# A change to a kernel

A Trainium2 kernel in Tile for eight cores. Each change is traced through the code before it is run; then its result is given, and at the end why.

## The inputs

From the reference program:

~~~python
kernel_name = 'mk_flamingo_gated_d1_seqx_r8_35eb1a'
~~~

The reference program's inputs, by name, type and shape, before any split over the cores:

~~~text
x: bfloat16 [32, 128, 128]
ctx_1024: bfloat16 [32, 128, 128]
g_xattn: bfloat16 [1]
g_ffn: bfloat16 [1]
L0_ffn_in_proj_w: bfloat16 [384, 128]
L0_ffn_in_proj_b: bfloat16 [384]
L0_ffn_out_proj_w: bfloat16 [128, 128]
L0_ffn_out_proj_b: bfloat16 [128]
L0_ffn_gate_w: bfloat16 [8, 128]
L0_ffn_gate_b: bfloat16 [8]
L0_ffn_expert_w: bfloat16 [8, 128, 128]
L0_ffn_expert_b: bfloat16 [8, 128]
L0_ffn_ln1_w: bfloat16 [128]
L0_ffn_ln1_b: bfloat16 [128]
L0_ffn_ln2_w: bfloat16 [128]
L0_ffn_ln2_b: bfloat16 [128]
~~~

## The kernel

This version passes the check below. Lines that stand in the diff are not repeated here, as marked.

~~~python
import numpy as np
import ml_dtypes
import concourse.bass as bass
from concourse import mybir
AF = mybir.ActivationFunctionType
ALU = mybir.AluOpType
BF = mybir.dt.bfloat16
F32 = mybir.dt.float32
SCALE = 8.0 ** -0.5
EPS = 1e-5
def input_shard_spec():
    ax = ("core_a", "core_b", "hbm")
    return {"x": (ax, None, None), "ctx_1024": (ax, None, None)}
def _tables():
    t = np.arange(128)
    ident = np.eye(128)
    hm = ((t[:, None] // 8) % 4 == np.arange(4)[None, :]).astype(np.float64)
    head_mask = np.repeat(hm, 128, axis=1)
    mask = np.where(t[:, None] <= t[None, :], 0.0, -1e30)
    inv = 1.0 / 10000.0 ** (np.arange(0, 8, 2) / 8.0)
    ang = t[:, None] * inv[None, :]
    cos = np.tile(np.repeat(np.cos(ang), 2, axis=1), (1, 16))
    sin = np.tile(np.repeat(np.sin(ang), 2, axis=1) * np.tile([1.0, -1.0], 4)[None, :], (1, 16))
    cen = ident - 1.0 / 128.0
    tie = np.zeros((128, 8))
    tie[1] = -np.arange(8) * 2.0 ** -18
    a = np.concatenate([ident, head_mask], axis=1)
    b = np.concatenate([mask, cos, sin, cen, tie], axis=1)
    return a.astype(ml_dtypes.bfloat16), b.astype(ml_dtypes.bfloat16)
def bc(ap, axis, n):
    a = ap.unsqueeze(axis)
# ... lines 32 to 219 stand in the diff
        ln1f = sb([128, 2], F32, name="ln1f")
        wgi = sb([128, 136], name="wgi")
# ... lines 222 to 354 stand in the diff
~~~

## The check

Each version is built for the chip and then run in the instruction-level simulator with its race detector on. The run must end, and the outputs must be finite and agree with the reference within bounds. A version can fail by a data race, a semaphore race, a deadlock, NaN or inf, wrong values, a read of memory that it has not written, or a refusal by the build. The simulator fills memory that was never written with NaN and refuses most reads of bytes that still belong to an earlier tile. Tile gives a tile its slot at its first write; tiles of one tag take their slots in the order in which the code first writes them, while other ready work may be reordered; a deadlock over slots is found when the kernel is built. The race detector takes semaphore waits and drains, with what follows from them, as order. Queue order serves between TensorE's matmuls and transposes, except in the row-tile case below; on another engine it does not order a compute instruction's write after an earlier compute instruction's read, whatever the distance. It also counts as data races, when nothing orders them, two engines on one PSUM bank and 32-partition quadrant, reads included; two matmuls from different row tiles of one tiling mode into one bank and quadrant; and two Pool instructions in which different Q7 cores both read or both write the same 16 partitions, the cores being counted from each operand's start partition. A wait on an engine's compute instruction covers its earlier compute instructions. Most reads of SBUF or PSUM bytes last written under another tensor's name are refused, padding included.

## Change 1, to the kernel above

~~~diff
--- before.py
+++ after.py
@@ -32,188 +32,272 @@
     s = list(a.shape)
     s[axis] = n
     return a.to_broadcast(s)
+class Plan:
+    OUT = {"PE": 200, "ACT": 110, "DVE": 110, "POOL": 130}
+    OWN = {"PE": 0, "ACT": 60, "DVE": 130, "POOL": 105}
+    def __init__(self, banks):
+        self.ops, self.wr, self.rd, self.banks = [], {}, {}, banks
+        self.holds = {}
+    def src(self, key, t):
+        self.ops.append(dict(alt=[], t=t, fn=None, deps=[], bias=0, al=[], keys=[]))
+        self.wr.setdefault(key, []).append(len(self.ops) - 1)
+    def op(self, alt, fn, rd=(), wr=(), al=(), bias=0):
+        deps = sorted({d for k in rd for d in self.wr[k]})
+        i = len(self.ops)
+        for tag, key in al:
+            self.holds[key] = tag
+        self.ops.append(dict(alt=alt, t=0, fn=fn, deps=deps, bias=bias, al=list(al), keys=list(rd) + list(wr)))
+        for k in wr:
+            self.wr.setdefault(k, []).append(i)
+        return i
+    def emit(self):
+        ops, n = self.ops, len(self.ops)
+        users = [[] for _ in ops]
+        for i, o in enumerate(ops):
+            for d in o["deps"]:
+                users[d].append(i)
+        tail = [0] * n
+        for i in range(n - 1, -1, -1):
+            o = ops[i]
+            c = min((a[1] for a in o["alt"]), default=0)
+            tail[i] = c + 110 + max((tail[u] for u in users[i]), default=0)
+        prio = [tail[i] + ops[i]["bias"] for i in range(n)]
+        last = {}
+        for i, o in enumerate(ops):
+            for k in o["keys"]:
+                if k in self.holds:
+                    last.setdefault(k, set()).add(i)
+        free = dict(self.banks)
+        eng_t = {"PE": 0, "ACT": 0, "DVE": 0, "POOL": 0}
+        end, who, left = [None] * n, [None] * n, set(range(n))
+        order, t, busy = [], 0, []
+        release = []
+        for i in list(left):
+            if not ops[i]["alt"]:
+                end[i], who[i] = ops[i]["t"], "DMA"
+                left.discard(i)
+        def ready_at(i, e):
+            r = 0
+            for d in ops[i]["deps"]:
+                if end[d] is None:
+                    return None
+                w = who[d]
+                r = max(r, end[d] + (0 if w == "DMA" else self.OWN[e] if w == e else self.OUT[w]))
+            return r
+        while left:
+            for rel in [x for x in release if x[0] <= t]:
+                free[rel[1]] += 1
+                release.remove(rel)
+            best = None
+            nxt = []
+            for i in left:
+                for e, c in ops[i]["alt"]:
+                    r = ready_at(i, e)
+                    if r is None:
+                        break
+                    if eng_t[e] > t or r > t:
+                        nxt.append(max(eng_t[e], r))
+                        continue
+                    if any(free[tag] <= 0 for tag, _ in ops[i]["al"]):
+                        continue
+                    key = (prio[i], -c)
+                    if best is None or key > best[0]:
+                        best = (key, i, e, c)
+            if best is None:
+                nxt += [x[0] for x in release]
+                t = min(x for x in nxt if x > t)
+                continue
+            _, i, e, c = best
+            end[i], who[i] = t + c, e
+            eng_t[e] = t + c
+            left.discard(i)
+            order.append((t, i, e))
+            for tag, _ in ops[i]["al"]:
+                free[tag] -= 1
+            for k in ops[i]["keys"]:
+                if k in last and i in last[k]:
+                    last[k].discard(i)
+                    if not last[k]:
+                        release.append((end[i] + self.OUT[e], self.holds[k]))
+        self.total = max(x for x in end)
+        self.log = [(t, e, i) for t, i, e in order]
+        for t, i, e in order:
+            ops[i]["fn"](e)
 def kernel(tc, ins, outs):
     nc = tc.nc
     pe, act, dve, pool = nc.tensor, nc.scalar, nc.vector, nc.gpsimd
+    ENG = {"PE": pe, "ACT": act, "DVE": dve, "POOL": pool}
     out = outs[0]
     ta, tb = _tables()
     ta = nc.inline_tensor(ta, name="tab_a")
     tb = nc.inline_tensor(tb, name="tab_b")
     with (
         tc.tile_pool(name="cst", bufs=1) as cst,
-        tc.tile_pool(name="wk", bufs=2) as wk,
         tc.tile_pool(name="ps_sc", bufs=2, space=bass.MemoryType.PSUM) as ps_sc,
         tc.tile_pool(name="ps_pv", bufs=1, space=bass.MemoryType.PSUM) as ps_pv,
         tc.tile_pool(name="ps_mm", bufs=3, space=bass.MemoryType.PSUM) as ps_mm,
+        tc.manual_schedule(),
     ):
         def sb(shape, dt=BF, name=None):
             return cst.tile(shape, dt, name=name)
         def mm(n, dt=F32, name=None):
-            t = ps_mm.tile([128, 256 if dt == F32 else 512], dt, name=name, tag="mm")
+            t = ps_mm.tile([128, 512 if dt == F32 else 1024], dt, name=name, tag="mm")
             return t[:, 0:n]
         def mm3(k, dt=F32, name=None):
             return mm(128 * k, dt, name).rearrange("p (k q) -> p k q", k=k)
         x_r = ins["x"][:, :, :].rearrange("b s d -> s b d")
         x_sb = sb([128, 4, 128], name="x_sb")
+        t1 = sb([128, 640], name="t1")
+        c_sb = sb([128, 4, 128], name="c_sb")
+        gg = sb([128, 2], name="gg")
+        win = sb([128, 3, 128], name="win")
+        t2 = sb([128, 520], name="t2")
         nc.sync.dma_start(out=x_sb[:, 0:1], in_=x_r[:, 0:1])
-        t1 = sb([128, 640], name="t1")
         nc.scalar.dma_start(out=t1[:], in_=ta[:, :])
-        c_sb = sb([128, 4, 128], name="c_sb")
         nc.sync.dma_start(out=c_sb[:], in_=ins["ctx_1024"][:, :, :].rearrange("b s d -> s b d"))
         nc.sync.dma_start(out=x_sb[:, 1:4], in_=x_r[:, 1:4])
-        gg = sb([128, 2], name="gg")
         nc.sync.dma_start(out=gg[:, 0:1], in_=ins["g_xattn"][:].partition_broadcast(128))
         nc.sync.dma_start(out=gg[:, 1:2], in_=ins["g_ffn"][:].partition_broadcast(128))
-        win = sb([128, 3, 128], name="win")
         nc.sync.dma_start(out=win[:], in_=ins["L0_ffn_in_proj_w"][:, :].rearrange("(k o) i -> o k i", k=3))
-        t2 = sb([128, 520], name="t2")
         nc.sync.dma_start(out=t2[:], in_=tb[:, :])
         ident = t1[:, 0:128]
         hmask = t1[:, 128:640].rearrange("p (j q) -> p j q", j=4)
         mask, cos, sin, cen = (t2[:, 128 * i:128 * i + 128] for i in range(4))
         tie = t2[:, 512:520]
         ones = sb([128, 128], name="ones")
+        mhalf = sb([128, 4], F32, name="mhalf")
+        warm = sb([128, 1], F32, name="warm")
+        dve.memset(mhalf[:], -0.5)
         dve.memset(ones[:], 1.0)
-        mhalf = sb([128, 4], F32, name="mhalf")
-        dve.memset(mhalf[:], -0.5)
-        warm = sb([128, 1], F32, name="warm")
         act.activation(warm[:], mhalf[:, 0:1], AF.Exp)
         va1 = sb([128, 4, 16, 9], name="va1")
         va2 = sb([128, 4, 16, 9], name="va2")
-        pool.memset(va1[:, :, :, 8], 1.0)
-        pool.memset(va2[:, :, :, 8], 1.0)
         bqp = sb([128, 128], name="bqp")
-        pool.memset(bqp[:], 0.0)
         bop = sb([128, 128], name="bop")
-        pool.memset(bop[:], 0.0)
         cbp = sb([128, 128], name="cbp")
-        pool.memset(cbp[:], 0.0)
         gbp = sb([128, 8], name="gbp")
-        pool.memset(gbp[:], 0.0)
         wg = sb([128, 128], name="wg")
-        pool.memset(wg[:], 0.0)
         zb1 = sb([128, 256], name="zb1")
-        pool.memset(zb1[:], 0.0)
+        gt = sb([128, 4, 128], name="gt")
+        for z in (bqp, gbp, wg, cbp):
+            pool.memset(z[:], 0.0)
+        dve.memset(va1[:, :, :, 8], 1.0)
+        wo = sb([128, 128], name="wo")
+        bvo = sb([128, 2], name="bvo")
+        ln1 = sb([128, 2], name="ln1")
+        wex = sb([128, 8, 128], name="wex")
+        bex = sb([8, 128], name="bex")
+        ln2 = sb([128, 2, 128], name="ln2")
         nc.sync.dma_start(out=bqp[0:1, :], in_=ins["L0_ffn_in_proj_b"][0:128].unsqueeze(0))
-        wo = sb([128, 128], name="wo")
         nc.sync.dma_start(out=wo[:], in_=ins["L0_ffn_out_proj_w"][:, :])
-        bvo = sb([128, 2], name="bvo")
         nc.sync.dma_start(out=bvo[:, 0:1], in_=ins["L0_ffn_in_proj_b"][256:384].unsqueeze(1))
         nc.sync.dma_start(out=bvo[:, 1:2], in_=ins["L0_ffn_out_proj_b"][:].unsqueeze(1))
-        ln1 = sb([128, 2], name="ln1")
         nc.sync.dma_start(out=ln1[:, 0:1], in_=ins["L0_ffn_ln1_w"][:].unsqueeze(1))
         nc.sync.dma_start(out=ln1[:, 1:2], in_=ins["L0_ffn_ln1_b"][:].unsqueeze(1))
         nc.sync.dma_start(out=wg[0:8, :], in_=ins["L0_ffn_gate_w"][:, :])
         nc.sync.dma_start(out=gbp[0:1, :], in_=ins["L0_ffn_gate_b"][:].unsqueeze(0))
-        wex = sb([128, 8, 128], name="wex")
         nc.sync.dma_start(out=wex[:], in_=ins["L0_ffn_expert_w"][:, :, :].rearrange("e f d -> f e d"))
-        bex = sb([8, 128], name="bex")
         nc.sync.dma_start(out=bex[:], in_=ins["L0_ffn_expert_b"][:, :])
         nc.sync.dma_start(out=cbp[8:9, :], in_=ins["L0_ffn_ln1_b"][:].unsqueeze(0))
-        ln2 = sb([128, 2, 128], name="ln2")
         nc.sync.dma_start(out=ln2[:, 0], in_=ins["L0_ffn_ln2_w"][:].partition_broadcast(128))
         nc.sync.dma_start(out=ln2[:, 1], in_=ins["L0_ffn_ln2_b"][:].partition_broadcast(128))
-        gt = [sb([128, 128], name=f"gt{i}") for i in range(2)]
-        for i in range(2):
-            pool.memset(gt[i][:], 0.0)
-            pool.memset(gt[i][:, 8:9], 1.0)
-        def rstd(var, n, tag):
-            ve = wk.tile([128, n], F32, name="ve", tag="ve" + tag)
-            pool.tensor_scalar(ve[:], var, EPS, 1.0, ALU.add, ALU.mult)
-            r = wk.tile([128, n], F32, name="rs", tag="rs" + tag)
-            pool.tensor_tensor(r[:], ve[:], mhalf[:, :n], ALU.pow)
-            return r
+        P = Plan({"sc": 2, "pv": 1, "mm": 3})
+        for k, t in dict(x0=2200, t1=3000, c=3800, x=4700, g=4500, win=5200, t2=6200, bqp=6500, wo=7000, bvo=8000, ln1=9000,
+                         wg=9300, gbp=9600, wex=10500, bex=11000, cb9=11300, ln2=12500).items():
+            P.src(k, t)
+        T = {}
+        def ev(e, dst, src):
+            (act.copy if e == "ACT" else ENG[e].tensor_copy)(dst, src)
+        def op(e, c, fn, rd=(), wr=(), al=(), b=None):
+            alt = [(e, c)] if isinstance(e, str) else list(zip(e, c))
+            P.op(alt, fn, rd, wr, al, 0 if b is None else BIAS[b])
+        BIAS = [6000, 4000, 2000, 0]
+        AD = ("ACT", "DVE")
+        for i, (z, v) in enumerate(((va2[:, :, :, 8], 1.0), (bop[:], 0.0), (zb1[:], 0.0))):
+            op("POOL", 300, lambda e, z=z, v=v: pool.memset(z, v), wr=[("va2", b) for b in range(4)] if i == 0 else ["bop0"] if i == 1 else ["zb1"])
+        def gt_init(e):
+            pool.memset(gt[:], 0.0)
+            pool.memset(gt[:, :, 8:9], 1.0)
+        op("POOL", 700, gt_init, wr=[("gt", b) for b in range(4)])
+        def rstd(key, var, n, b):
+            T[key] = sb([128, n], F32, name=f"rstd{len(P.ops)}")
+            ve = sb([128, n], F32, name=f"veps{len(P.ops)}")
+            def f(e):
+                pool.tensor_scalar(ve[:], var, EPS, 1.0, ALU.add, ALU.mult)
+                pool.tensor_tensor(T[key][:], ve[:], mhalf[:, :n], ALU.pow)
+            op("POOL", 760 if n == 1 else 1090, f, [("mv", key)], [key], b=b)
+        def stats(key, src, rd, cost, b):
+            s = sb([128, 6], F32, name=f"bnst{len(P.ops)}")
+            m = sb([128, 2], F32, name=f"bnmv{len(P.ops)}")
+            T["m", key] = m
+            op("DVE", cost, lambda e: dve.bn_stats(s[:], src()), rd, [("st", key)], b=b)
+            op("DVE", 75, lambda e: dve.bn_aggr(m[:], s[:]), [("st", key)], [("mv", key)], b=b)
+        tg = sb([128, 2], F32, name="tg")
+        xn = sb([128, 4, 128], name="xn")
+        kT1 = sb([128, 4, 128], name="kT1")
+        qm1 = sb([128, 4, 4, 128], name="qm1")
+        op("ACT", 95, lambda e: act.activation(tg[:], gg[:], AF.Tanh), ["g"], ["tg"])
+        def kt_t(e):
+            T["kT1p"] = mm3(4, BF, "kT1p")
+            for b in range(4):
+                pe.transpose(T["kT1p"][:, b], c_sb[:, b], ident)
+        op("PE", 428, kt_t, ["t1", "c"], ["kT1p"], al=[("mm", "kT1p")], b=0)
+        op(AD, (520, 331), lambda e: ev(e, kT1[:], T["kT1p"]), ["kT1p"], ["kT1"], b=0)
         st = sb([128, 4, 6], F32, name="st")
         mv = sb([128, 4, 2], F32, name="mv")
-        xn = sb([128, 4, 128], name="xn")
-        kT1 = sb([128, 4, 128], name="kT1")
-        qm1 = [sb([128, 4, 128], name=f"qm1_{b}") for b in range(4)]
-        tg = sb([128, 2], F32, name="tg")
-        def q_prep(b, r):
-            dve.tensor_scalar(xn[:, b], x_sb[:, b], mv[:, b, 0:1], r, ALU.subtract, ALU.mult)
-            ps = mm(128, BF, "qp")
-            pe.transpose(ps, xn[:, b], ident)
-            dve.tensor_tensor(qm1[b][:], bc(ps, 1, 4), hmask, ALU.mult)
-        dve.bn_stats(st[:, 0], x_sb[:, 0])
-        dve.bn_aggr(mv[:, 0], st[:, 0])
-        r0 = rstd(mv[:, 0, 1:2], 1, "1")
-        ps = mm3(4, BF, "kT1p")
         for b in range(4):
-            pe.transpose(ps[:, b], c_sb[:, b], ident)
-        dve.tensor_copy(kT1[:], ps)
-        q_prep(0, r0[:])
-        act.activation(tg[:], gg[:], AF.Tanh)
+            op("DVE", 202, lambda e, b=b: dve.bn_stats(st[:, b], x_sb[:, b]), ["x0" if b == 0 else "x"], [("st1", b)], b=b)
+            op("DVE", 75, lambda e, b=b: dve.bn_aggr(mv[:, b], st[:, b]), [("st1", b)], [("mv", ("r1", min(b, 1)))], b=b)
+        rstd(("r1", 0), mv[:, 0, 1:2], 1, 0)
+        rstd(("r1", 1), mv[:, 1:4, 1], 3, 1)
         for b in range(4):
-            act.mul(va1[:, b, :, 0:8], c_sb[:, b].rearrange("p (h d) -> p h d", h=16), tg[:, 0:1])
-        for b in range(1, 4):
-            dve.bn_stats(st[:, b], x_sb[:, b])
-        for b in range(1, 4):
-            dve.bn_aggr(mv[:, b], st[:, b])
-        rs = rstd(mv[:, 1:4, 1], 3, "3")
+            def va(e, b=b):
+                src = c_sb[:, b].rearrange("p (h d) -> p h d", h=16)
+                if e == "ACT":
+                    act.mul(va1[:, b, :, 0:8], src, tg[:, 0:1])
+                else:
+                    pool.tensor_scalar(va1[:, b, :, 0:8], src, tg[:, 0:1], 1.0, ALU.mult, ALU.mult)
+            op(("POOL", "ACT"), (340, 293), va, ["c", "tg"], [("va1", b)], b=b)
+            def xnf(e, b=b):
+                r = T["r1", min(b, 1)]
+                dve.tensor_scalar(xn[:, b], x_sb[:, b], mv[:, b, 0:1], r[:, max(b - 1, 0):max(b, 1)], ALU.subtract, ALU.mult)
+            op("DVE", 223, xnf, [("r1", min(b, 1))], [("xn", b)], b=b)
+            def qpf(e, b=b):
+                T["qp", b] = mm(128, BF, f"qp{b}")
+                pe.transpose(T["qp", b], xn[:, b], ident)
+            op("PE", 107, qpf, [("xn", b), "t1"], [("qp", b)], al=[("mm", ("qp", b))], b=b)
+            op("DVE", 335, lambda e, b=b: dve.tensor_tensor(qm1[:, b], bc(T["qp", b], 1, 4), hmask, ALU.mult),
+               [("qp", b)], [("qm", 1, b)], b=b)
         r_all = sb([128, 8, 16], F32, name="r_all")
-        def attention(kT, qm, va, causal):
-            pv = ps_pv.tile([128, 256], F32, name="pv", tag="pv")[:, 0:144].rearrange("p (h d) -> p h d", d=9)
+        def attention(L, b, kT, qm, va, causal, keys):
             for hf in range(2):
-                sc = ps_sc.tile([128, 2, 512], F32, name="sc", tag="sc")
-                if causal:
+                S = ("S", L, b, hf)
+                def sf(e, hf=hf, S=S):
+                    sc = T[S] = ps_sc.tile([128, 2, 512], F32, name="sc", tag="sc")
+                    if causal:
+                        for g in range(2):
+                            pe.matmul(sc[:, g], lhsT=ident, rhs=bc(mask, 1, 4), start=True, stop=False)
                     for g in range(2):
-                        pe.matmul(sc[:, g], lhsT=ident, rhs=bc(mask, 1, 4), start=True, stop=False)
-                for g in range(2):
-                    lo = 32 * (2 * hf + g)
-                    pe.matmul(sc[:, g], lhsT=kT[lo:lo + 32], rhs=qm[lo:lo + 32], start=not causal, stop=True)
-                p = wk.tile([128, 8, 128], BF, name="p", tag="p", bufs=3)
-                act.activation(p[:], sc[:].rearrange("p g (j q) -> p (g j) q", j=4), AF.Exp, scale=SCALE)
-                for i in range(8):
-                    h = 8 * hf + i
-                    pe.matmul(pv[:, h], lhsT=p[:, i], rhs=va[:, h], start=True, stop=True)
-            return pv
-        def normalize(pv, idx, dt, tag):
-            r = r_all[:, idx]
-            dve.reciprocal(r, pv[:, :, 8])
-            o = wk.tile([128, 16, 8], dt, name="o", tag=tag)
-            dve.tensor_tensor(o[:], pv[:, :, 0:8], bc(r, 2, 8), ALU.mult)
-            return o
-        def stats(src):
-            s = wk.tile([128, 6], F32, name="s6", tag="s6", bufs=3)
-            m = wk.tile([128, 2], F32, name="m2", tag="m2", bufs=3)
-            dve.bn_stats(s[:], src)
-            dve.bn_aggr(m[:], s[:])
-            return m, rstd(m[:, 1:2], 1, "1")
-        x2s, hTs, kT2, qm2 = [], [], [], []
-        def layer1(b):
-            pv = attention(kT1[:, b], qm1[b][:].rearrange("p j q -> p (j q)"), va1[:, b], False)
-            o = normalize(pv, b, F32, "o1")
-            x2 = sb([128, 128], F32, name=f"x2_{b}")
-            dve.tensor_tensor(x2[:], o[:].rearrange("p h d -> p (h d)"), x_sb[:, b], ALU.add)
-            x2s.append(x2)
-        def prep2(b):
-            m, r = stats(x2s[b][:])
-            h = wk.tile([128, 128], BF, name="h", tag="h")
-            dve.tensor_scalar(h[:], x2s[b][:], m[:, 0:1], r[:], ALU.subtract, ALU.mult)
-            hc = wk.tile([128, 2, 128], BF, name="hc", tag="hc")
-            pool.tensor_tensor(hc[:, 1].rearrange("p (i t) -> p i t", t=2)[:, :, ::-1], h[:].rearrange("p (i t) -> p i t", t=2),
-                               sin.rearrange("p (i t) -> p i t", t=2), ALU.mult)
-            dve.tensor_tensor(hc[:, 0], h[:], cos, ALU.mult)
-            ps = mm3(2, F32, "hp")
-            pe.matmul(ps[:, 0], lhsT=h[:], rhs=ident, start=True, stop=True)
-            pe.matmul(ps[:, 1], lhsT=hc[:, 0], rhs=ident, start=True, stop=False)
-            pe.matmul(ps[:, 1], lhsT=hc[:, 1], rhs=ident, start=False, stop=True)
-            hT = sb([128, 2, 128], name=f"hT{b}")
-            act.copy(hT[:], ps)
-            ps = mm3(2, F32, "qkp")
-            pe.matmul(ps[:, 0], lhsT=wT[:, 0], rhs=hT[:, 1], start=True, stop=False)
-            pe.matmul(ps[:, 0], lhsT=bqp[:], rhs=ones[:], start=False, stop=True)
-            pe.matmul(ps[:, 1], lhsT=wT[:, 1], rhs=hT[:, 1], start=True, stop=True)
-            pv = mm(128, F32, "vp")
-            pe.matmul(pv, lhsT=hT[:, 0], rhs=wT[:, 2], start=True, stop=True)
-            qk = sb([128, 2, 128], name=f"qk{b}")
-            act.copy(qk[:], ps)
-            act.copy(va2[:, b, :, 0:8], pv.rearrange("p (h d) -> p h d", h=16))
-            qm = sb([128, 4, 128], name=f"qm2_{b}")
-            dve.tensor_tensor(qm[:], bc(qk[:, 0], 1, 4), hmask, ALU.mult)
-            hTs.append(hT)
-            kT2.append(qk)
-            qm2.append(qm)
+                        lo = 32 * (2 * hf + g)
+                        pe.matmul(sc[:, g], lhsT=kT[lo:lo + 32], rhs=qm[lo:lo + 32], start=not causal, stop=True)
+                op("PE", 1200 if causal else 640, sf, keys + ["t2"] * causal, [S], al=[("sc", S)], b=b)
+                p = sb([128, 8, 128], name=f"p{L}{b}{hf}")
+                op("ACT", 904, lambda e, p=p, S=S: act.activation(p[:], T[S][:].rearrange("p g (j q) -> p (g j) q", j=4), AF.Exp, scale=SCALE),
+                   [S], [("p", L, b, hf)], b=b)
+                def pvf(e, hf=hf, p=p):
+                    if hf == 0:
+                        T["pv", L, b] = ps_pv.tile([128, 16, 9], F32, name="pv", tag="pv")
+                    for i in range(8):
+                        h = 8 * hf + i
+                        pe.matmul(T["pv", L, b][:, h], lhsT=p[:, i], rhs=va[:, h], start=True, stop=True)
+                op("PE", 320, pvf, [("p", L, b, hf), (f"va{L}", b)] + [("pv", L, b)] * hf, [("pv", L, b)],
+                   al=[("pv", ("pv", L, b))] if hf == 0 else [], b=b)
+            r = r_all[:, 4 * L - 4 + b]
+            op("DVE", 165, lambda e: dve.reciprocal(r, T["pv", L, b][:, :, 8]), [("pv", L, b)], [("r", L, b)], b=b)
+            o = sb([128, 16, 8], F32 if L == 1 else BF, name=f"o{L}{b}")
+            op("DVE", 202, lambda e: dve.tensor_tensor(o[:], T["pv", L, b][:, :, 0:8], bc(r, 2, 8), ALU.mult),
+               [("pv", L, b), ("r", L, b)], [("o", L, b)], b=b)
+            return o[:].rearrange("p h d -> p (h d)")
         wT = sb([128, 3, 128], name="wT")
         woT = sb([128, 128], name="woT")
         weT = sb([128, 8, 128], name="weT")
@@ -222,133 +306,171 @@
         cg = sb([128, 8], F32, name="cg")
         w2t = sb([128, 128], F32, name="w2t")
         b2t = sb([128, 128], F32, name="b2t")
-        def weights_a():
-            ps = mm3(3, BF, "wTp")
+        def wt_t(e):
+            T["wTp"] = mm3(3, BF, "wTp")
             for k in range(3):
-                pe.transpose(ps[:, k], win[:, k], ident)
-            dve.tensor_copy(wT[:], ps)
-        def weights_b():
-            ps = mm(128, F32, "woTp")
-            pe.matmul(ps, lhsT=wo[:], rhs=cen, start=True, stop=True)
-            act.copy(woT[:], ps)
-            ps = mm(128, F32, "bop_p")
+                pe.transpose(T["wTp"][:, k], win[:, k], ident)
+        op("PE", 321, wt_t, ["t1", "win"], ["wTp"], al=[("mm", "wTp")])
+        op(AD, (400, 265), lambda e: ev(e, wT[:], T["wTp"]), ["wTp"], ["wT"])
+        def wo_t(e):
+            T["woTp"] = mm(128, F32, "woTp")
+            pe.matmul(T["woTp"], lhsT=wo[:], rhs=cen, start=True, stop=True)
+        op("PE", 107, wo_t, ["t2", "wo"], ["woTp"], al=[("mm", "woTp")])
+        op(AD, (158, 198), lambda e: ev(e, woT[:], T["woTp"]), ["woTp"], ["woT"])
+        def bo_f(e):
+            ps = T["bopp"] = mm(128, F32, "bop_p")
             pe.matmul(ps, lhsT=bvo[:, 0:1].to_broadcast([128, 128]), rhs=woT[:], start=True, stop=False)
             pe.matmul(ps, lhsT=bvo[:, 1:2].to_broadcast([128, 128]), rhs=cen, start=False, stop=True)
-            dve.tensor_copy(bop[0:1, :], ps[0:1])
-            pool.tensor_copy(ln1f[:], ln1[:])
-            pool.tensor_copy(zb1[:, 127:128], ln1[:, 1:2])
-            pool.tensor_copy(wgi[:, 8:136], ident)
-            ps = mm(128, BF, "gwp")
-            pe.transpose(ps, wg[:], ident)
-            dve.tensor_copy(wgi[:, 0:8], ps[:, 0:8])
-            ps = mm(8, F32, "cgp")
+        op("PE", 214, bo_f, ["t2", "bvo", "woT"], ["bopp"], al=[("mm", "bopp")])
+        op(AD, (158, 198), lambda e: ev(e, bop[0:1, :], T["bopp"][0:1]), ["bopp", "bop0"], ["bop"])
+        op("POOL", 125, lambda e: pool.tensor_copy(ln1f[:], ln1[:]), ["ln1"], ["ln1f"])
+        op("POOL", 125, lambda e: pool.tensor_copy(zb1[:, 127:128], ln1[:, 1:2]), ["ln1", "zb1"], ["zb"])
+        op(("POOL", "DVE"), (230, 102), lambda e: ENG[e].tensor_copy(wgi[:, 8:136], ident), ["t1"], ["wgi8"])
+        def gw_t(e):
+            T["gwp"] = mm(128, BF, "gwp")
+            pe.transpose(T["gwp"], wg[:], ident)
+        op("PE", 107, gw_t, ["t1", "wg"], ["gwp"], al=[("mm", "gwp")])
+        op("DVE", 70, lambda e: dve.tensor_copy(wgi[:, 0:8], T["gwp"][:, 0:8]), ["gwp"], ["wgi"])
+        def cg_f(e):
+            ps = T["cgp"] = mm(8, F32, "cgp")
             pe.matmul(ps, lhsT=ones[:], rhs=tie, start=True, stop=False)
             pe.matmul(ps, lhsT=ones[:], rhs=gbp[:], start=False, stop=False)
             pe.matmul(ps, lhsT=ln1[:, 1:2].to_broadcast([128, 128]), rhs=wgi[:, 0:8], start=False, stop=True)
-            dve.tensor_copy(cg[:], ps)
-            for q in range(2):
-                ps = mm3(4, BF, "weTp")
-                for e in range(4):
-                    pe.transpose(ps[:, e], wex[:, 4 * q + e], ident)
-                dve.tensor_copy(weT[:, 4 * q:4 * q + 4], ps)
-            ps = mm(128, F32, "cbp_p")
-            for e in range(8):
-                pe.matmul(ps, lhsT=zb1[:, 127 - e:255 - e], rhs=weT[:, e], start=(e == 0), stop=(e == 7))
-            dve.tensor_tensor(cbp[0:8, :], ps[0:8], bex[:], ALU.add)
-            pool.tensor_scalar(w2t[:], ln2[:, 0], tg[:, 1:2], 1.0, ALU.mult, ALU.mult)
-            pool.tensor_scalar(b2t[:], ln2[:, 1], tg[:, 1:2], 1.0, ALU.mult, ALU.mult)
-        def attn2(b):
-            pv = attention(kT2[b][:, 1], qm2[b][:].rearrange("p j q -> p (j q)"), va2[:, b], True)
-            return normalize(pv, 4 + b, BF, "o2")
-        def moe(b, o, yout):
-            x2b = wk.tile([128, 128], F32, name="x2b", tag="x2b")
-            pool.tensor_tensor(x2b[:], x2s[b][:], b2t[:], ALU.add)
-            ps = mm(128, BF, "oT")
-            pe.transpose(ps, o[:].rearrange("p h d -> p (h d)"), ident)
-            oT = wk.tile([128, 128], BF, name="oTs", tag="oTs")
-            dve.tensor_copy(oT[:], ps)
-            hT = hTs[b][:, 0]
-            yp = mm3(2, F32, "yp")
-            pe.matmul(yp[:, 0], lhsT=hT, rhs=ident, start=True, stop=False)
-            pe.matmul(yp[:, 0], lhsT=ones[:], rhs=bop[:], start=False, stop=False)
-            pe.matmul(yp[:, 1], lhsT=ident, rhs=hT, start=False, stop=False)
-            pe.matmul(yp[:, 1], lhsT=bop[:], rhs=ones[:], start=False, stop=False)
-            pe.matmul(yp[:, 0], lhsT=oT[:], rhs=woT[:], start=False, stop=False)
-            pe.matmul(yp[:, 1], lhsT=woT[:], rhs=oT[:], start=False, stop=True)
-            m, r = stats(yp[:, 0])
-            yw = wk.tile([128, 128], BF, name="yw", tag="yw")
-            act.mul(yw[:], yp[:, 1], ln1f[:, 0:1])
-            lz = mm(136, F32, "lz")
-            pe.matmul(lz, lhsT=yw[:], rhs=wgi[:], start=True, stop=True)
-            zp = ps_sc.tile([128, 8, 128], F32, name="zp", tag="sc")
-            for q in range(2):
-                pe.matmul(zp[:, 4 * q:4 * q + 4], lhsT=yw[:], rhs=weT[:, 4 * q:4 * q + 4], start=True, stop=True)
-            l = wk.tile([128, 8], F32, name="l", tag="l")
-            dve.scalar_tensor_tensor(l[:], lz[:, 0:8], r[:], cg[:], ALU.mult, ALU.add)
-            z9 = wk.tile([128, 128], BF, name="z9", tag="z9")
-            act.mul(z9[:], lz[:, 8:136], r[:])
-            m8 = wk.tile([128, 8], F32, name="m8", tag="m8")
-            dve.max(m8[:], l[:])
-            d = wk.tile([128, 8], F32, name="d", tag="d")
-            dve.tensor_tensor(d[:], l[:], m8[:, 0:1].to_broadcast([128, 8]), ALU.subtract)
-            e8 = wk.tile([128, 8], F32, name="e8", tag="e8")
-            z = wk.tile([128, 1], F32, name="z", tag="z")
-            act.activation(e8[:], d[:], AF.Exp, accum_out=z[:])
-            sl = wk.tile([128, 8], F32, name="sl", tag="sl")
-            dve.tensor_tensor(sl[:], l[:], m8[:, 1:2].to_broadcast([128, 8]), ALU.is_ge)
-            zs = wk.tile([128, 8, 128], BF, name="zs", tag="zs")
-            act.copy(zs[:], zp[:])
-            rz = wk.tile([128, 1], F32, name="rz", tag="rz")
-            dve.reciprocal(rz[:], z[:])
-            es = wk.tile([128, 8], F32, name="es", tag="es")
-            dve.tensor_tensor(es[:], e8[:], sl[:], ALU.mult)
-            rr = wk.tile([128, 1], F32, name="rr", tag="rr")
-            dve.tensor_tensor(rr[:], rz[:], r[:], ALU.mult)
-            g2 = wk.tile([128, 8, 2], BF, name="g2", tag="g2")
-            dve.tensor_tensor(g2[:], bc(es[:], 2, 2), bc(rr[:].to_broadcast([128, 8]), 2, 2), ALU.mult)
-            g = gt[b % 2]
-            dve.tensor_tensor(g[:, 0:8], es[:], rz[:].to_broadcast([128, 8]), ALU.mult)
-            dg = wk.tile([128, 8, 128], BF, name="dg", tag="dg")
-            dve.tensor_tensor(dg[:].rearrange("p e (i t) -> p e i t", t=2), bc(ident.rearrange("p (i t) -> p i t", t=2), 1, 8),
-                              bc(g2[:], 2, 64), ALU.mult)
-            gps = mm(128, BF, "gT")
-            pe.transpose(gps, g[:], ident)
-            gT = wk.tile([128, 128], BF, name="gTs", tag="gTs")
-            act.copy(gT[:], gps)
-            ps = mm(128, F32, "y2")
-            pe.matmul(ps, lhsT=ident, rhs=z9[:], start=True, stop=False)
-            pe.matmul(ps, lhsT=gT[:], rhs=cbp[:], start=False, stop=False)
-            for e in range(8):
-                pe.matmul(ps, lhsT=dg[:, e], rhs=zs[:, e], start=False, stop=(e == 7))
-            m, r = stats(ps)
-            t = wk.tile([128, 128], F32, name="t", tag="t")
-            dve.scalar_tensor_tensor(t[:], ps, m[:, 0:1], w2t[:], ALU.subtract, ALU.mult)
-            dve.scalar_tensor_tensor(yout, t[:], r[:], x2b[:], ALU.mult, ALU.add)
+        op("PE", 130, cg_f, ["t2", "gbp", "ln1", "wgi"], ["cgp"], al=[("mm", "cgp")])
+        op("DVE", 73, lambda e: dve.tensor_copy(cg[:], T["cgp"]), ["cgp"], ["cg"])
+        def we_t(e):
+            T["weTp"] = mm3(8, BF, "weTp")
+            for x in range(8):
+                pe.transpose(T["weTp"][:, x], wex[:, x], ident)
+        op("PE", 856, we_t, ["t1", "wex"], ["weTp"], al=[("mm", "weTp")])
+        op("DVE", 600, lambda e: ev(e, weT[:], T["weTp"]), ["weTp"], ["weT"])
+        def cb_f(e):
+            ps = T["cbpp"] = mm(128, F32, "cbpp")
+            for x in range(8):
+                pe.matmul(ps, lhsT=zb1[:, 127 - x:255 - x], rhs=weT[:, x], start=(x == 0), stop=(x == 7))
+        op("PE", 856, cb_f, ["weT", "zb"], ["cbpp"], al=[("mm", "cbpp")])
+        op("DVE", 202, lambda e: dve.tensor_tensor(cbp[0:8, :], T["cbpp"][0:8], bex[:], ALU.add), ["cbpp", "bex", "cb9"], ["cbp"])
+        op("POOL", 340, lambda e: pool.tensor_scalar(w2t[:], ln2[:, 0], tg[:, 1:2], 1.0, ALU.mult, ALU.mult), ["ln2", "tg"], ["w2t"])
+        op("POOL", 340, lambda e: pool.tensor_scalar(b2t[:], ln2[:, 1], tg[:, 1:2], 1.0, ALU.mult, ALU.mult), ["ln2", "tg"], ["b2t"])
         o_r = out[:, :, :].rearrange("(r b) s d -> s r b d", r=8)
-        def send(b, y):
-            every = sb([128, 8, 128], name=f"every{b}")
-            with tc.collective(replica_groups=[list(range(8))], shared_outs=[every[:]], sems=1) as cc:
-                (recv,) = cc.sems
-                cc.remote_dma_broadcast_einops(every[:], y[:], remote_sem=recv, repeat="R p f -> S p R f")
-                cc.wait_inc(recv, 16, acquire=[every[:]])
-            nc.sync.dma_start(out=o_r[:, :, b], in_=every[:])
-        q_prep(1, rs[:, 0:1])
-        layer1(0)
-        q_prep(2, rs[:, 1:2])
-        weights_a()
-        layer1(1)
-        q_prep(3, rs[:, 2:3])
-        prep2(0)
-        layer1(2)
-        prep2(1)
-        layer1(3)
-        weights_b()
-        prep2(2)
-        o0 = attn2(0)
-        prep2(3)
+        def batch(b):
+            o1 = attention(1, b, kT1[:, b], qm1[:, b].rearrange("p j q -> p (j q)"), va1[:, b], False, [("qm", 1, b), "kT1"])
+            x2 = sb([128, 128], F32, name=f"x2_{b}")
+            op(("DVE", "POOL"), (202, 409), lambda e: ENG[e].tensor_tensor(x2[:], o1, x_sb[:, b], ALU.add), [("o", 1, b)], [("x2", b)], b=b)
+            k = ("rs2", b)
+            stats(k, lambda: x2[:], [("x2", b)], 202, b)
+            rstd(k, T["m", k][:, 1:2], 1, b)
+            h = sb([128, 128], name=f"h{b}")
+            hc = sb([128, 2, 128], name=f"hc{b}")
+            op("DVE", 256, lambda e: dve.tensor_scalar(h[:], x2[:], T["m", k][:, 0:1], T[k][:], ALU.subtract, ALU.mult), [k, ("x2", b)], [("h", b)], b=b)
+            prs = "p (i t) -> p i t"
+            op(("DVE", "POOL"), (135, 383), lambda e: ENG[e].tensor_tensor(hc[:, 0], h[:], cos, ALU.mult), [("h", b), "t2"], [("hc", b)], b=b)
+            op(("DVE", "POOL"), (135, 383), lambda e: ENG[e].tensor_tensor(hc[:, 1].rearrange(prs, t=2)[:, :, ::-1], h[:].rearrange(prs, t=2),
+               sin.rearrange(prs, t=2), ALU.mult), [("h", b), "t2"], [("hc", b)], b=b)
+            def hp(e):
+                ps = T["hp", b] = mm3(2, F32, f"hp{b}")
+                pe.matmul(ps[:, 0], lhsT=h[:], rhs=ident, start=True, stop=True)
+                pe.matmul(ps[:, 1], lhsT=hc[:, 0], rhs=ident, start=True, stop=False)
+                pe.matmul(ps[:, 1], lhsT=hc[:, 1], rhs=ident, start=False, stop=True)
+            op("PE", 320, hp, [("h", b), ("hc", b)], [("hp", b)], al=[("mm", ("hp", b))], b=b)
+            hT = sb([128, 2, 128], name=f"hT{b}")
+            op(AD, (264, 331), lambda e: ev(e, hT[:], T["hp", b]), [("hp", b)], [("hT", b)], b=b)
+            def qkp(e):
+                ps = T["qkv", b] = mm3(3, F32, f"qkv{b}")
+                pe.matmul(ps[:, 0], lhsT=wT[:, 0], rhs=hT[:, 1], start=True, stop=False)
+                pe.matmul(ps[:, 0], lhsT=bqp[:], rhs=ones[:], start=False, stop=True)
+                pe.matmul(ps[:, 1], lhsT=wT[:, 1], rhs=hT[:, 1], start=True, stop=True)
+                pe.matmul(ps[:, 2], lhsT=hT[:, 0], rhs=wT[:, 2], start=True, stop=True)
+            op("PE", 428, qkp, [("hT", b), "wT", "bqp"], [("qkv", b)], al=[("mm", ("qkv", b))], b=b)
+            qk = sb([128, 2, 128], name=f"qk{b}")
+            op(AD, (264, 331), lambda e: ev(e, qk[:], T["qkv", b][:, 0:2]), [("qkv", b)], [("qk", b)], b=b)
+            op(AD, (158, 198), lambda e: ev(e, va2[:, b, :, 0:8], T["qkv", b][:, 2].rearrange("p (h d) -> p h d", h=16)), [("qkv", b)], [("va2", b)], b=b)
+            qm = sb([128, 4, 128], name=f"qm2_{b}")
+            op("DVE", 335, lambda e: dve.tensor_tensor(qm[:], bc(qk[:, 0], 1, 4), hmask, ALU.mult), [("qk", b)], [("qm", 2, b)], b=b)
+            o2 = attention(2, b, qk[:, 1], qm[:].rearrange("p j q -> p (j q)"), va2[:, b], True, [("qm", 2, b)])
+            def otp(e):
+                T["oTp", b] = mm(128, BF, f"oTp{b}")
+                pe.transpose(T["oTp", b], o2, ident)
+            op("PE", 107, otp, [("o", 2, b)], [("oTp", b)], al=[("mm", ("oTp", b))], b=b)
+            oT = sb([128, 128], name=f"oT{b}")
+            op(AD, (158, 131), lambda e: ev(e, oT[:], T["oTp", b]), [("oTp", b)], [("oT", b)], b=b)
+            def ypf(e):
+                yp = T["yp", b] = mm3(2, F32, f"yp{b}")
+                ht = hT[:, 0]
+                pe.matmul(yp[:, 0], lhsT=ht, rhs=ident, start=True, stop=False)
+                pe.matmul(yp[:, 0], lhsT=ones[:], rhs=bop[:], start=False, stop=False)
+                pe.matmul(yp[:, 0], lhsT=oT[:], rhs=woT[:], start=False, stop=True)
+                pe.matmul(yp[:, 1], lhsT=ident, rhs=ht, start=True, stop=False)
+                pe.matmul(yp[:, 1], lhsT=bop[:], rhs=ones[:], start=False, stop=False)
+                pe.matmul(yp[:, 1], lhsT=woT[:], rhs=oT[:], start=False, stop=True)
+            op("PE", 642, ypf, [("oT", b), "woT", "bop"], [("yp", b)], al=[("mm", ("yp", b))], b=b)
+            k1 = ("rs3", b)
+            stats(k1, lambda: T["yp", b][:, 0], [("yp", b)], 198, b)
+            rstd(k1, T["m", k1][:, 1:2], 1, b)
+            r = T[k1]
+            yw = sb([128, 128], name=f"yw{b}")
+            op("ACT", 251, lambda e: act.mul(yw[:], T["yp", b][:, 1], ln1f[:, 0:1]), [("yp", b), "ln1f"], [("yw", b)], b=b)
+            def lzf(e):
+                T["lz", b] = mm(136, F32, f"lz{b}")
+                pe.matmul(T["lz", b], lhsT=yw[:], rhs=wgi[:], start=True, stop=True)
+            op("PE", 113, lzf, [("yw", b), "wgi", "wgi8"], [("lz", b)], al=[("mm", ("lz", b))], b=b)
+            def zpf(e):
+                zp = T["zp", b] = ps_sc.tile([128, 8, 128], F32, name="zp", tag="sc")
+                for q in range(2):
+                    pe.matmul(zp[:, 4 * q:4 * q + 4], lhsT=yw[:], rhs=weT[:, 4 * q:4 * q + 4], start=True, stop=True)
+            op("PE", 854, zpf, [("yw", b), "weT"], [("zp", b)], al=[("sc", ("zp", b))], b=b)
+            zs = sb([128, 8, 128], name=f"zs{b}")
+            op(AD, (904, 1135), lambda e: ev(e, zs[:], T["zp", b][:]), [("zp", b)], [("zs", b)], b=b)
+            f8 = {n: sb([128, 8], F32, name=f"{n}{b}") for n in ("l", "m8", "d", "e8", "sl", "es")}
+            l, m8, d, e8, sl, es = (f8[n] for n in ("l", "m8", "d", "e8", "sl", "es"))
+            z, rz, rr = (sb([128, 1], F32, name=f"{n}{b}") for n in ("z", "rz", "rr"))
+            g2 = sb([128, 8, 2], name=f"g2{b}")
+            dg = sb([128, 8, 128], name=f"dg{b}")
+            z9 = sb([128, 128], name=f"z9{b}")
+            op("DVE", 138, lambda e: dve.scalar_tensor_tensor(l[:], T["lz", b][:, 0:8], r[:], cg[:], ALU.mult, ALU.add), [("lz", b), k1, "cg"], [("l", b)], b=b)
+            op("ACT", 251, lambda e: act.mul(z9[:], T["lz", b][:, 8:136], r[:]), [("lz", b), k1], [("z9", b)], b=b)
+            op("DVE", 77, lambda e: dve.max(m8[:], l[:]), [("l", b)], [("m8", b)], b=b)
+            op("DVE", 75, lambda e: dve.tensor_tensor(d[:], l[:], m8[:, 0:1].to_broadcast([128, 8]), ALU.subtract), [("m8", b)], [("d", b)], b=b)
+            op("ACT", 193, lambda e: act.activation(e8[:], d[:], AF.Exp, accum_out=z[:]), [("d", b)], [("e8", b)], b=b)
+            op("DVE", 75, lambda e: dve.tensor_tensor(sl[:], l[:], m8[:, 1:2].to_broadcast([128, 8]), ALU.is_ge), [("m8", b)], [("sl", b)], b=b)
+            op("DVE", 75, lambda e: dve.reciprocal(rz[:], z[:]), [("e8", b)], [("rz", b)], b=b)
+            op("DVE", 75, lambda e: dve.tensor_tensor(es[:], e8[:], sl[:], ALU.mult), [("e8", b), ("sl", b)], [("es", b)], b=b)
+            op("DVE", 75, lambda e: dve.tensor_tensor(rr[:], rz[:], r[:], ALU.mult), [("rz", b)], [("rr", b)], b=b)
+            op("DVE", 80, lambda e: dve.tensor_tensor(g2[:], bc(es[:], 2, 2), bc(rr[:].to_broadcast([128, 8]), 2, 2), ALU.mult),
+               [("es", b), ("rr", b)], [("g2", b)], b=b)
+            op("DVE", 75, lambda e: dve.tensor_tensor(gt[:, b, 0:8], es[:], rz[:].to_broadcast([128, 8]), ALU.mult), [("es", b), ("rz", b)], [("gt", b)], b=b)
+            op("DVE", 602, lambda e: dve.tensor_tensor(dg[:].rearrange("p e (i t) -> p e i t", t=2), bc(ident.rearrange(prs, t=2), 1, 8),
+               bc(g2[:], 2, 64), ALU.mult), [("g2", b)], [("dg", b)], b=b)
+            def gtp(e):
+                T["gTp", b] = mm(128, BF, f"gTp{b}")
+                pe.transpose(T["gTp", b], gt[:, b], ident)
+            op("PE", 107, gtp, [("gt", b)], [("gTp", b)], al=[("mm", ("gTp", b))], b=b)
+            gT = sb([128, 128], name=f"gT{b}")
+            op(AD, (158, 131), lambda e: ev(e, gT[:], T["gTp", b]), [("gTp", b)], [("gT", b)], b=b)
+            def y2f(e):
+                ps = T["y2", b] = mm(128, F32, f"y2{b}")
+                pe.matmul(ps, lhsT=ident, rhs=z9[:], start=True, stop=False)
+                pe.matmul(ps, lhsT=gT[:], rhs=cbp[:], start=False, stop=False)
+                for x in range(8):
+                    pe.matmul(ps, lhsT=dg[:, x], rhs=zs[:, x], start=False, stop=(x == 7))
+            op("PE", 800, y2f, [("z9", b), ("gT", b), "cbp", ("dg", b), ("zs", b)], [("y2", b)], al=[("mm", ("y2", b))], b=b)
+            k2 = ("rs4", b)
+            stats(k2, lambda: T["y2", b], [("y2", b)], 198, b)
+            rstd(k2, T["m", k2][:, 1:2], 1, b)
+            x2b = sb([128, 128], F32, name=f"x2b{b}")
+            op("POOL", 409, lambda e: pool.tensor_tensor(x2b[:], x2[:], b2t[:], ALU.add), [("x2", b), "b2t"], [("x2b", b)], b=b)
+            t = sb([128, 128], F32, name=f"tfin{b}")
+            op("DVE", 263, lambda e: dve.scalar_tensor_tensor(t[:], T["y2", b], T["m", k2][:, 0:1], w2t[:], ALU.subtract, ALU.mult),
+               [("mv", k2), ("y2", b), "w2t"], [("t", b)], b=b)
+            op("DVE", 263, lambda e: dve.scalar_tensor_tensor(ys[b][:], t[:], T[k2][:], x2b[:], ALU.mult, ALU.add), [("t", b), k2, ("x2b", b)], [("y", b)], b=b)
+            def send(e):
+                n = cc.remote_dma_broadcast_einops(every[b][:], ys[b][:], remote_sem=cc.sems[b], repeat="R p f -> S p R f")
+                cc.wait_inc(cc.sems[b], n, acquire=[every[b][:]])
+                nc.sync.dma_start(out=o_r[:, :, b], in_=every[b][:])
+            op("POOL", 300, send, [("y", b)], [("sent", b)], b=b)
+        ys = [sb([128, 128], name=f"y{b}") for b in range(4)]
+        every = [sb([128, 8, 128], name=f"every{b}") for b in range(4)]
         for b in range(4):
-            y = sb([128, 128], name=f"y{b}")
-            nxt = attn2(b + 1) if b < 3 else None
-            moe(b, o0, y[:])
-            send(b, y)
-            o0 = nxt
+            batch(b)
+        with tc.collective(replica_groups=[list(range(8))], shared_outs=[v[:] for v in every], sems=4) as cc:
+            P.emit()
~~~

### Trace

1. Hunks in order.
   - Hunk 1a: class `Plan`, a list scheduler over PE, ACT, DVE and POOL, with slot counts `sc` 2, `pv` 1, `mm` 3.
   - Hunk 1b: pool `wk` goes and `tc.manual_schedule()` comes in. `mm` tiles become 512 F32 or 1024 BF. Memsets move: `va1` to DVE; `va2`, `bop`, `zb1`, `gt` into planned POOL ops. `gt` becomes one `[128, 4, 128]` tile.
   - Hunk 1c: `rstd`, `stats`, layer-1 preparation and `attention` become planned ops with keys. `p`, `o` and the small tiles become single `cst` tiles.
   - Hunk 2a: weight preparation becomes planned; `weTp` grows to eight transposes.
   - Hunk 2b: `batch(b)` merges layer 1, the projections, layer 2, MoE and `send`. `qkp` and `vp` join in one bank, and `yp` gets two start flags.
   - Hunk 2c: one collective with `sems=4` surrounds `P.emit()`.

2. PSUM space. `sc` is [128, 2, 512] F32, 4096 B or two banks, times 2 = 4. `pv` is 16·9·4 = 576 B, padded to one bank. `mm` is 512·4 = 2048 B or 1024·2 = 2048 B, times 3 = 3. The total is 8, which is all there is. `weTp` takes 8·128 BF = 2048 B, exactly a bank; `qkv` takes 3·128·4 = 1536 B. Each matmul output stays in one bank.

3. SBUF. The sixteen `p` tiles of 2 KiB make 32 KiB. `every`, `zs` and `dg` add 8 KiB each, and `qm1` and the four `qm2` tiles 4 KiB each. The rest is small, far below 208 KiB. Names could collide under bufs=1: `z9{b}` gives z90 beside z0, `x2_{b}` differs from `x2b{b}`, and `bnst`, `bnmv`, `rstd`, `veps` carry `len(P.ops)`, which grows between calls. No pair is equal.

4. Does `emit` ever call a reader before its writer? Traced order now decides the RAW edges, so every read of what a planned op writes needs a key or a transitive path.
   - Layer 1, b=0: `bn_stats` on "x0", then `bn_aggr`, `rstd`, `xnf`, `qpf` (with "t1"), and `qm1`.
   - For b=1..3, three `bn_aggr` ops write `("mv", ("r1", 1))`, and `rstd(("r1", 1), ...)` is registered after that loop, so it depends on all three. The slice `max(b-1,0):max(b,1)` gives 0:1, 0:1, 1:2, 2:3, right for n=1 and n=3.
   - `ypf` reads `hT` without its key, but `oT` descends from `hT`. `d` reads `l` through `m8`; `rr` reads `r` through `rz`, `e8`, `d`, `l`.
   - `lzf` needs both column groups of `wgi` and names "wgi" and "wgi8". `cgp` reads only columns 0:8 and names "wgi".
   - `cbp` rows 0:8 come after "cb9"; `bop` comes after "bop0", `zb` after "zb1".

5. Suspicion: the DVE write `gt[:, b, 0:8]` has rd `[("es", b), ("rz", b)]` and no edge to `gt_init`. Could `gt_init` come later and zero the gates? At t=0 POOL has four ops ready: 300+300+300+700 = 1600. The first source arrives at 2200, so no other POOL op can be chosen before. `gt_init` starts by 900 in the plan and is traced ahead of every gate write; Tile then orders the WAW. `gtp` depends on both. The `va2` column-8 memset likewise comes first, and its bytes are disjoint from `0:8`.

6. Closures. Does a lambda see a later value? The loops at kernel level bind `b=b`, `z=z, v=v`; `attention` binds `hf`, `S`, `p`. In `batch`, `k`, `k1`, `k2` and `r` are set once per call, and `b` is a parameter. `T[key]` and `T["m", key]` are set during construction, so `T["m", k][:, 1:2]` exists when `rstd` is called. `ys`, `every` and `cc` are bound before `P.emit()`.

7. Slots. An op with `al` is chosen only if `free[tag] > 0`, and a slot returns at `end[i] + OUT[e]` of the last user. So every accessor of the old tile is traced before the new tile's first write.
   - First trips for `pv`: pv(1,0) is taken at hf=0. Its users are two `pvf`, the reciprocal and the product; the fifth accessor can only be another tile's. `pvf` hf=1 lists its key twice, and the second visit finds it discarded.
   - Could the holder of a slot need the same tag? `y2` is freed by `bn_stats` and `tfin`, which need no mm. `lz` is freed by `l`, which needs "cg", and `cgp` needs an mm slot. Three `lz` alive before `cgp` would stop the planner. But `cgp` needs "t2", "gbp", "ln1" and "wgi", ready soon after 9600, and lies on no batch chain, while each `lz` follows two attentions of its batch, and PE gets idle gaps. `lz` of three batches would have to precede it, and batches are spread by BIAS. Its own tail holds the whole MoE chain. This does not arise.
   - The `pv` slot taken at hf=0 is freed only after an hf=1 score, which needs `sc`; `sc` holders end at an exponential or at `zs`, neither of which needs `pv`.

8. PSUM flags. `yp[:, 0]` is start, middle, stop; then `yp[:, 1]` starts in the same bank. The Trainium skill's PSUM page says that `first_mm` clears bits, not data, so the finished `yp[:, 0]` stands. The groups in `hp` and `qkv` also run one after the other. The new layout adds no interleaving.

9. Bank conflicts. `yw` on ACT and `bn_stats` on DVE read one `yp` bank; `qk` and `va2` may be on different engines on one `qkv` bank; `l` and `z9` share `lz`. Each pair is within one tile, where Tile serialises two engines on a bank. The score matmuls of row groups lo=0 and 32 (then 64 and 96) write `sc[:, 0]` and `sc[:, 1]`, two banks, as `g` indexes 512 F32.

10. Operands. No POOL choice touches PSUM: `va1` reads `c_sb`, `x2` reads `o1` and `x_sb`, `hc` reads `h`, `wgi` reads `ident`. The engine choices of PSUM readers are ACT or DVE only. DVE ops have one PSUM tensor at most. Pool operands all start at partition 0, so the cores match.

11. Collective. Each `b` has its own `cc.sems[b]`, one broadcast and one wait, so no wait mixes increments of two batches. `n` is the return value where the constant 16 stood; the definition is out of sight, and the use as a count is consistent with the argument. `acquire=[every[b][:]]` precedes the DMA that reads `every[b]`. POOL may stall at the wait, but every core builds the same plan, so all cores send in the same order and each has sent `b` before waiting on it. No cycle follows.

12. Arithmetic. Softmax, gates and the final affine use the same formulas; `qkv[:, 2]` replaces `vp`, and `gt[:, b]` has its ones column 8 from `gt_init`.

13. Weighing. No certain fault was found. The riskiest new access is the gate write to `gt` without an edge to its initialisation, closed by the plan's start by 900 of `op("POOL", 700, gt_init, ...)`. What remains open is the unseen return value `n` and the wide collective. The forecast is a pass.

Verdict before the run: it passes the check (chance of passing: 77 in 100).

### Result

The version passed the check.

## Why change 1 passed

A near version deadlocked:

~~~text
concourse.bass_interp.DeadlockException: Deadlock detected!
Tile t1_271 (needed by I-917, InstTensorScalarPtr from kernel.py::463) is waiting for a slot of tag 't1' (without tag= or offset=, a tile's tag is its name) of pool 'cst' (bufs=1); all of that tag's slots are held by t1_109.
If the tiles on a line above must be live at the same time, raise bufs= for their tag or give some of them another tag.
Core 0, ins I-921, InstReciprocal from kernel.py::436 deadlocked waiting for instruction I-917, InstTensorScalarPtr from kernel.py::463 to start in instruction I-921
[cut]
~~~

From that version to this one:

~~~diff
--- before.py
+++ after.py
@@ -221,6 +221,6 @@
         op("POOL", 700, gt_init, wr=[("gt", b) for b in range(4)])
         def rstd(key, var, n, b):
-            T[key] = sb([128, n], F32, name=f"r{len(T)}")
-            ve = sb([128, n], F32, name=f"ve{len(T)}")
+            T[key] = sb([128, n], F32, name=f"rstd{len(P.ops)}")
+            ve = sb([128, n], F32, name=f"veps{len(P.ops)}")
             def f(e):
                 pool.tensor_scalar(ve[:], var, EPS, 1.0, ALU.add, ALU.mult)
@@ -228,6 +228,6 @@
             op("POOL", 760 if n == 1 else 1090, f, [("mv", key)], [key], b=b)
         def stats(key, src, rd, cost, b):
-            s = sb([128, 6], F32, name=f"s{len(T)}")
-            m = sb([128, 2], F32, name=f"m{len(T)}")
+            s = sb([128, 6], F32, name=f"bnst{len(P.ops)}")
+            m = sb([128, 2], F32, name=f"bnmv{len(P.ops)}")
             T["m", key] = m
             op("DVE", cost, lambda e: dve.bn_stats(s[:], src()), rd, [("st", key)], b=b)
@@ -460,5 +460,5 @@
             x2b = sb([128, 128], F32, name=f"x2b{b}")
             op("POOL", 409, lambda e: pool.tensor_tensor(x2b[:], x2[:], b2t[:], ALU.add), [("x2", b), "b2t"], [("x2b", b)], b=b)
-            t = sb([128, 128], F32, name=f"t{b}")
+            t = sb([128, 128], F32, name=f"tfin{b}")
             op("DVE", 263, lambda e: dve.scalar_tensor_tensor(t[:], T["y2", b], T["m", k2][:, 0:1], w2t[:], ALU.subtract, ALU.mult),
                [("mv", k2), ("y2", b), "w2t"], [("t", b)], b=b)
~~~

The easiest break was tile names. A tile without a tag takes its name as tag, and `cst` has bufs=1, so two live tiles of one name cannot both get a slot.

In the near version `name=f"t{b}"` gives `t1` for b=1, which is also the 640-column table in `t1 = sb([128, 640], name="t1")`. The message says so: "Tile t1_271 ... is waiting for a slot of tag 't1'", all slots "held by t1_109". The table is still read later, as `ident`, by work traced after the final step of batch 1, likely that of later batches. `tc.manual_schedule()` keeps each engine in the traced order, so later readers stand behind the waiting write: the table's slot cannot be released first and Tile finds the cycle while building; no program results.

Here that line reads `name=f"tfin{b}"`, which meets no other name. The `rstd` and `stats` names changed too: `veps`, `bnst` and `bnmv` with `len(P.ops)` are unique because an `op` call follows each allocation. Their old `len(T)` names are not blamed by the message; whether one also collided was not run.

The rule (tag equals name, one slot) comes from the message and from `tc.tile_pool(name="cst", bufs=1)`.

On a chip. No chip run of this version is shown, and a pass in the simulator leaves that open.

The trace in hindsight. The forecast was right. Step 3 decided it in part: it asked whether names collide under bufs=1 and checked `z9{b}`, `x2_{b}` and the `len(P.ops)` names, but did not set `tfin{b}` against `t1` and `t2`.



Step 11 is false in "POOL may stall at the wait": `cc.wait_inc` by default executes nothing and holds no engine; later accesses of `every[b]` wait. Step 11 also left `n` open as out of sight; the pass settles that for the simulator.

Step 7's `lz` argument leaned on estimated plan times; the completed build settles it.

To carry over: when tiles move into a bufs=1 pool with generated names, expand each f-string over its loop and compare with every fixed name, since an untagged tile's tag is its name and, where `tc.manual_schedule()` fixes an engine's order, a namesake whose reads stand behind the new tile's first write on that engine deadlocks the build.
